# A change to a kernel

A Trainium2 kernel in raw Bass. Each change is traced through the code before it is run; then its result is given, and at the end why.

## The inputs

From the reference program:

~~~python
kernel_name = 'mk_early_fusion_embed_d1_tok_img768_r4_3b362c'
~~~

The reference program's inputs, by name, type and shape:

~~~text
x: float32 [8, 3, 128, 128]
x_txt: int32 [8, 128]
itok_BS_0_4999: int32 [8, 128]
mask_BS_i0_1: int32 [8, 128]
pos_BS: int32 [8, 128]
L0_tok_patch_w: float32 [192, 3, 16, 16]
L0_tok_patch_b: float32 [192]
L0_tok_ln_g: float32 [192]
L0_tok_ln_b: float32 [192]
L0_tok_qkv_w: float32 [192, 576]
L0_tok_qkv_b: float32 [576]
L0_tok_proj_w: float32 [192, 192]
L0_tok_proj_b: float32 [192]
L0_tok_ff1_w: float32 [192, 768]
L0_tok_ff1_b: float32 [768]
L0_tok_ff2_w: float32 [768, 192]
L0_tok_ff2_b: float32 [192]
L0_txt_word_table: float32 [30522, 192]
L0_txt_domain_table: float32 [1250, 128]
L0_txt_pos_table: float32 [128, 192]
L0_txt_type_table: float32 [2, 192]
L0_txt_proj_w: float32 [192, 128]
L0_txt_proj_b: float32 [192]
L0_txt_ln_gamma: float32 [192]
L0_txt_ln_beta: float32 [192]
L0_attn_ln1_g: float32 [192]
L0_attn_ln1_b: float32 [192]
L0_attn_attn_qkv_w: float32 [192, 576]
L0_attn_attn_qkv_b: float32 [576]
L0_attn_attn_proj_w: float32 [192, 192]
L0_attn_attn_proj_b: float32 [192]
L0_attn_ssm_qkv_w: float32 [192, 576]
L0_attn_ssm_qkv_b: float32 [576]
L0_attn_ssm_out_w: float32 [192, 192]
L0_attn_ssm_out_b: float32 [192]
L0_attn_ssm_ln_g: float32 [192]
L0_attn_ssm_ln_b: float32 [192]
L0_attn_out_w: float32 [192, 192]
L0_attn_out_b: float32 [192]
L0_attn_mlp_w1: float32 [192, 768]
L0_attn_mlp_b1: float32 [768]
L0_attn_mlp_w2: float32 [768, 192]
L0_attn_mlp_b2: float32 [192]
L0_attn_lnm_g: float32 [192]
L0_attn_lnm_b: float32 [192]
L0_ffn_gate_w: float32 [16, 192]
L0_ffn_shared_wg: float32 [2, 192, 768]
L0_ffn_shared_wu: float32 [2, 192, 768]
L0_ffn_shared_wd: float32 [2, 768, 192]
L0_ffn_wg: float32 [16, 192, 768]
L0_ffn_wu: float32 [16, 192, 768]
L0_ffn_wd: float32 [16, 768, 192]
~~~

## The kernel

This version passes the check below. Parts that the changes do not touch are left out, as marked.

~~~python
import numpy as np
import concourse.bass as bass
from concourse import mybir
from contextlib import ExitStack
F32 = mybir.dt.float32
I32 = mybir.dt.int32
U32 = mybir.dt.uint32
ALU = mybir.AluOpType
ACT = mybir.ActivationFunctionType
AX = mybir.AxisListType
B = 8
IMG = 64
TXT = 128
L = IMG + TXT
D = 192
KC = 2
DC = D // KC
FF = 768
FM = FF // 128
NH, DH = 12, 16
HG = NH // 4
NI = B * IMG
IT = NI // 128
PAIRS = B // 2
PT = 2 * L
TP = PT // 128
NT = PAIRS * TP
NTOK = B * L
QC = L // 2
E_R, E_S = 16, 2
NE = E_R + E_S
TOPK = 2
RT = (TOPK * NTOK + E_R * 127) // 128
NEG = -10000.0
WINDOW = 64
# ... lines 36 to 41 stand in the diff
                  ("tok_k_b", HG), ("tok_proj_b", KC), ("ln1_g", KC), ("ln1_b", KC), ("q_b", HG), ("k_b", HG),
                  ("q2_b", HG), ("k2_b", HG), ("attn_proj_b", KC), ("ssm_ln_g", KC), ("ssm_ln_b", KC),
                  ("lnm_g", KC), ("lnm_b", KC), ("mlp_b1", FM)]:
# ... lines 45 to 54 left out
def build(nc, a, out):
    ctx = ExitStack()
    with ctx:
        def sb(name, shape, dt=F32):
            return ctx.enter_context(nc.sbuf_tensor(name, shape, dt))
        def sem(name):
            return ctx.enter_context(nc.semaphore(name))
        ident = sb("ident", [128, 128])
        ones = sb("ones", [1, 512])
# ... lines 64 to 68 left out
        w_qk = sb("w_qk", [DC, 4, KC, HG * 128])
        w_v = sb("w_v", [DC, KC, 2 * D])
# ... lines 71 to 76 left out
        w_m1 = sb("w_m1", [DC, KC, FF])
        w_m2 = sb("w_m2", [128, FM, D])
        w_gate = sb("w_gate", [DC, KC, E_R])
        minus_half = sb("minus_half", [128, 4])
        phi_b = sb("phi_b", [128, 2 * HG])
# ... lines 82 to 90 stand in the diff
        ones_sq = sb("ones_sq", [128, 128])
# ... lines 92 to 97 stand in the diff
        PS = ctx.enter_context(nc.psum_tensor("PS", [128, 8, 512], F32))
        ld_const = sem("ld_const")
        ld_patch = sem("ld_patch")
        ld_tok = sem("ld_tok")
        ld_txt = sem("ld_txt")
        ld_attn = sem("ld_attn")
        ld_moe = sem("ld_moe")
        ld_idx = sem("ld_idx")
        gathered = [sem(f"gathered{b}") for b in range(B)]
        set_up = sem("set_up")
        vs = sem("dve_step")
        stored = sem("stored")
# ... lines 110 to 116 stand in the diff
            d_m d_cnt d_slot zeroed scattered
            e_up e_sg e_gu e_dn e_acc
            r_w0 r_w1 r_d0 r_d1 r_x0 r_x1 r_xT r_xe r_g r_sg r_u r_h r_y r_ye r_st0 r_st1 fetched0 fetched1 fetched2 final""".split()
        S = {n: sem(n) for n in names}
# ... lines 121 to 135 left out
        zA = tb("zA", [128, IT, D])
# ... lines 137 to 149 left out
        words = tb("words", [128, B, D])
# ... lines 151 to 160 left out
        x3 = sb("x3", [128, NT, D])
        w_sgu = sb("w_sgu", [DC, E_S, 2, KC, FF])
        w_sdn = sb("w_sdn", [128, E_S, FM, D])
# ... lines 164 to 176 stand in the diff
        nm = tb2("nm", [QC, 2, 2])
        pb = tb2("pb", [QC, 2, SQ + 1])
        pts = tb2("pts", [QC + 1, 2, 3 * QC])
        lin = tb2("lin", [QC, 2, L + QC])
        aoT = tb2("aoT", [128, 2, HG, PT])
        slT = tb2("slT", [DC, KC, PT])
# ... lines 183 to 189 stand in the diff
        def tb3(name, shape, dt=F32):
            return scr3.enter_context(nc.sbuf_tensor(name, shape, dt))
        lg = tb3("lg", [128, NT, E_R])
        r1 = tb3("r1", [128, 4, NT])
        mask = tb3("mask", [128, NT, E_R])
        before = tb3("before", [128, NT, E_R])
        count = tb3("count", [128, E_R])
# ... lines 197 to 219 left out
        def col(name, i=0, n=128):
            return cols[0:n, COLS[name] + i:COLS[name] + i + 1]
        def row(name, n=D):
            return rows[0:1, ROWS[name]:ROWS[name] + n]
# ... lines 224 to 241 left out
        def _(sp):
# ... lines 243 to 248 left out
            for dst, name in ((pe_tab, "pe_tab"), (w_tff1, "w_tff1"), (w_tff2, "w_tff2"), (w_tq, "w_tq"),
                              (w_tk, "w_tk"), (w_tv, "w_tv"), (w_tproj, "w_tproj")):
                sp.dma_start(dst[:, :, :], a[name]).then_inc(ld_tok, 16)
            sp.dma_start(w_qk[:, :, :, :], a["w_qk"]).then_inc(ld_attn, 16)
            for dst, name in ((rank, "rank"), (w_v, "w_v"), (w_aproj, "w_aproj"), (w_sout, "w_sout"),
                              (w_out, "w_out"), (w_m1, "w_m1"), (w_m2, "w_m2"), (w_gate, "w_gate")):
                sp.dma_start(dst[:, :, :], a[name]).then_inc(ld_attn, 16)
            sp.dma_start(causal[:, :], a["causal"]).then_inc(ld_attn, 16)
            for dst, name in ((keep, "keep"), (pick_sum, "pick_sum"), (head_rows, "head_rows")):
                sp.dma_start(dst[:, :], a[name]).then_inc(ld_attn, 16)
            for dst, name in ((earlier, "earlier"), (steps, "steps"), (tile_no, "tile_no")):
                sp.dma_start(dst[:, :], a[name]).then_inc(ld_moe, 16)
# ... lines 261 to 268 stand in the diff
                sp.dma_start(w_sdn[:, e, :, :], a["shared_wd"][e]).then_inc(ld_moe, 16)
            sp.wait_ge(S["d_slot"], 1)
            sp.wait_ge(S["scattered"], 16 * TOPK * NT)
            def load(i, n, j):
                static = isinstance(i, int)
                if not static or i >= 2:
                    sp.wait_ge(S["r_u"], i - 1)
                at = slice(i, i + 1) if static else bass.ds(i, 1)
                e = sp.value_load(expert[0:1, at], min_val=0, max_val=E_R - 1)
                for k, name in enumerate(("wg", "wu")):
                    sp.dma_start(w_rgu[:, j, k, :, :], a[name][bass.ds(e, 1)].rearrange("o p c n -> p (o c) n")).then_inc(S[f"r_w{j}"], 16)
# ... lines 280 to 283 left out
            for s in range(3):
                sp.wait_ge(S["final"], 4 * (s + 1))
                for t in range(4 * s, 4 * s + 4):
                    p, t = divmod(t, TP)
                    if t == 0:
                        for k in range(2):
                            sp.dma_start(out[2 * p + k, 0:IMG, :], acc[IMG * k:IMG * k + IMG, TP * p, :]).then_inc(stored, 16)
                    else:
                        sp.dma_start(out[2 * p + t - 1, IMG:L, :], acc[:, TP * p + t, :]).then_inc(stored, 16)
            sp.wait_ge(stored, 16 * 2 * B)
        @block.gpsimd
        def _(pool):
            pool.memset(ones[:, :], 1.0).then_inc(set_up, 1)
            pool.memset(minus_half[:, :], -0.5).then_inc(set_up, 1)
# ... lines 298 to 304 stand in the diff
            for b in range(B):
                for j, (dst, table) in enumerate(((words, "word_table"), (types, "type_table"), (poss, "pos_table"),
                                                  (dom, "domain_table"))):
                    pool.indirect_dma_start(dst[:, b, :], None, a[table],
                                            bass.IndirectOffsetOnAxis(ap=ids[:, j, b:b + 1].bitcast(U32), axis=0)
                                            ).then_inc(gathered[b], 16)
                if b == 3:
                    for i in range(IT):
                        pool.wait_ge(S["a_ve"], i + 1)
                        pool.tensor_tensor(rs[:, i:i + 1], ve[:, i:i + 1], minus_half[:, 0:1], ALU.pow).then_inc(S["a_rs"], 1)
            for b in range(B):
                pool.wait_ge(gathered[b], 64)
                pool.tensor_tensor(types[:, b, :], types[:, b, :], poss[:, b, :], ALU.add).then_inc(S["t_tp"], 1)
            pool.wait_ge(ld_txt, 48)
            def text_gain(b):
                pool.wait_ge(S["t_z"], b + 1)
                pool.tensor_tensor(zT_[:, b % 2, :], zT_[:, b % 2, :], gam_txt[:, :], ALU.mult).then_inc(S["t_g"], 1)
                pool.wait_ge(S["t_g"], b + 1)
                pool.tensor_tensor(h_sb[:, IT + b, :], zT_[:, b % 2, :], bet_txt[:, :], ALU.add).then_inc(S["h_txt"], 1)
            for b in range(B):
                pool.wait_ge(S["t_ve"], b + 1)
                pool.tensor_tensor(rsT[:, b:b + 1], veT[:, b:b + 1], minus_half[:, 0:1], ALU.pow).then_inc(S["t_rs"], 1)
# ... lines 327 to 363 stand in the diff
                    bb, g = divmod(n, HG)
                    pool.wait_ge(S["b_rc"], it * (8 * HG) + (4 * n + 4))
                    o, d = (x[:, n % 2, :].rearrange("p (y s) -> p y s", y=2) for x in (o_raw, o_rec))
                    pool.tensor_tensor(aoT[:, :, g, IMG * bb:IMG * bb + IMG], o[:, :, 0:IMG], d[:, :, 0:IMG], ALU.mult)
                    pool.tensor_tensor(aoT[:, :, g, 128 + TXT * bb:128 + TXT * bb + TXT], o[:, :, IMG:L], d[:, :, IMG:L],
                                       ALU.mult).then_inc(S["b_ao"], 1)
                for u in range(2 * NH):
                    bb, h = divmod(u, NH)
                    if u >= 2:
                        pool.wait_ge(S["b_att"], it * (2 * NH) + (u - 1))
                    pool.tensor_tensor(qx[:, u % 2, :, :], qk[:, 0:3:2, h // 4, L * bb:L * bb + L],
                                       head_rows[:, h % 4:h % 4 + 1].rearrange("p (a b) -> p a b", a=1).broadcast_to([128, 2, L]),
                                       ALU.mult).then_inc(S["b_qx"], 1)
                    if u >= 12 and u % 4 == 0:
                        scale_group(u // 4 - 3)
                for n in range(2 * HG - 3, 2 * HG):
# ... lines 380 to 391 stand in the diff
                for k in range(TOPK):
                    pool.indirect_dma_start(x_slots, bass.IndirectOffsetOnAxis(ap=slot[:, k, t:t + 1].bitcast(U32), axis=0),
                                            x3[:, t, :], None).then_inc(S["scattered"], 16)
            def store(i, n, j):
                pool.wait_ge(S["r_ye"], i + 3)
                at = slice(i, i + 1) if isinstance(i, int) else bass.ds(i, 1)
                pool.dma_start(y_tiles[at].rearrange("o p d -> p o d"), ys[:, j:j + 1, :]).then_inc(S[f"r_st{j}"], 16)
# ... lines 399 to 407 left out
        def _(act):
            act.wait_ge(ld_const, 48)
            act.wait_ge(S["a_zT"], IT)
            for c in range(KC):
                act.activation(xT[:, c, :], PS[0:DC, 4 + c, :], ACT.Identity, bias=col("tok_ln_b", c, DC),
                               scale=col("tok_ln_g", c, DC)).then_inc(S["a_xg"], 1)
# ... lines 414 to 418 left out
            def gelu_tanh(base):
                for m in range(FM):
                    bank = m % 4 if base == 0 else 2 + m % 4
# ... lines 422 to 441 left out
            for i in range(IT):
                act.wait_ge(S["a_sub"], i + 1)
                act.activation(pA[:, i % 2, :, :], pA[:, i % 2, :, :], ACT.Exp).then_inc(S["a_exp"], 1)
# ... lines 445 to 447 left out
                act.activation(ptA[:, :, :].rearrange("p h q -> p (h q)"),
                               PS[0:IMG, 4:7, :].rearrange("p a b -> p (a b)"), ACT.Copy).then_inc(S["a_ptc"], 1)
# ... lines 450 to 484 stand in the diff
                        act.wait_ge(S["b_o"], it * (2 * NH) + (u - 1))
                    act.activation(pts[:, u % 2, :], PS[0:QC + 1, 3, 0:3 * QC], ACT.Copy).then_inc(S["b_ptc"], 1)
                def group_out(n):
# ... lines 488 to 490 left out
                    act.activation(o_raw[:, n % 2, :], PS[:, 5 + n % HG, 0:2 * L], ACT.Copy).then_inc(S["b_oc"], 1)
# ... lines 492 to 504 left out
                def gain(done, ready, dst, g_name, b_name, bank):
                    act.wait_ge(S[ready], it * TP + TP)
                    for c in range(KC):
# ... lines 508 to 519 stand in the diff
            def shared(e):
                with act.Fori(0, 3) as s:
# ... lines 522 to 553 left out
        def _(dve):
# ... lines 555 to 557 left out
            def link(ins, alone=False):
                links[0] += 1
                ins.then_inc(vs, 1)
                dve.wait_ge(vs, links[1] + links[0])
                if alone:
                    carry()
# ... lines 564 to 568 left out
            dve.tensor_scalar(phi_b[:, :], cols[:, COLS["q2_b"]:COLS["q2_b"] + 2 * HG], 1e-4, None, ALU.add)
# ... lines 570 to 607 left out
            def less_maximum(i):
                dve.wait_ge(S["a_s"], i + 1)
                sc = PS[:, 0:4, 0:HG * IMG].rearrange("p r (g k) -> p r g k", k=IMG)
                link(dve.reduce_max(mxA[:, :].rearrange("p (r g) -> p r g", r=4), sc, AX.X))
                if i >= 2:
                    dve.wait_ge(S["a_pT"], i - 1)
# ... lines 614 to 624 stand in the diff
                    dve.wait_ge(S["a_on"], i)
                link(dve.reciprocal(rcA[:, :].rearrange("p (h o) -> p h o", o=1), o[:, :, DH:DH + 1]))
                dve.tensor_tensor(oA[:, i, :, :], o[:, :, 0:DH],
                                  rcA[:, :].rearrange("p (h o) -> p h o", o=1).broadcast_to([128, NH, DH]), ALU.mult
                                  ).then_inc(S["a_on"], 1)
            for c in range(KC):
                dve.wait_ge(S["a_pj"], c + 1)
                dve.scalar_tensor_tensor(y1T[:, c, :], PS[0:DC, c, :], col("tok_proj_b", c, DC), xT[:, c, :],
                                         ALU.add, ALU.add).then_inc(S["a_x1"], 1)
            def norm(src, dst, v, r, done, n, arrive=None):
                for t in range(TP):
                    if arrive is not None:
                        link(arrive(t), True)
                    ins = dve.bn_stats(st[:, t, :], src(t))
                link(ins, True)
                for t in range(TP):
                    ins = dve.bn_aggr(mv[:, t, :], st[:, t, :])
                link(ins)
                dve.tensor_scalar(ve[:, 0:TP], mv[:, 0:TP, 1], 1e-5, None, ALU.add).then_inc(S[v], 1)
                dve.wait_ge(S[r], n + 1)
# ... lines 645 to 670 stand in the diff
                        dve.wait_ge(S["b_dn"], it * (2 * HG) + (n + 1))
                        if n >= 2:
                            dve.wait_ge(S["b_ao"], it * (2 * HG) + (n - 1))
                    at = slice(QC * quarter, QC * quarter + QC)
                    dve.reciprocal(o_rec[:, n % 2, at], PS[:, 4, at]).then_inc(S["b_rc"], 1)
                for u in range(2 * NH):
                    dve.wait_ge(S["b_s"], it * (2 * NH) + (u + 1))
# ... lines 678 to 693 left out
                dve.wait_ge(S["c_so"], it * TP + TP)
                dve.wait_ge(S["c_x3c"], it + 1)
                norm(lambda t: PS[:, t, 0:D], lambda t: z[:, t, :], "c_ve1", "c_rs1", "c_z1", it)
                for c in range(KC):
                    dve.wait_ge(S["c_pj"], it * KC + (c + 1))
# ... lines 699 to 717 stand in the diff
                return v.rearrange("p (t o) -> p t o", o=1).broadcast_to([128, NT, E_R])
            logits = PS[:, 2, 0:NT * E_R].rearrange("p (t e) -> p t e", e=E_R)
            link(dve.reduce_max(r1[:, 0, :], logits, AX.X))
            dve.tensor_tensor(lg[:, :, :], logits, over(r1[:, 0, :]), ALU.subtract).then_inc(S["c_ls"], 1)
# ... lines 722 to 725 left out
            for k in range(TOPK):
                top, first, hot = r1[:, 2 + k, :], r1[:, 0, :], chosen[:, k, :, :]
# ... lines 728 to 745 left out
            for t in range(NT):
                dst = before[:, t + 1, :] if t + 1 < NT else count[:, :]
# ... lines 748 to 782 left out
            def routed_sum(s):
                dve.wait_ge(S[f"fetched{s}"], 16 * TOPK * 4)
                dve.wait_ge(S["e_acc"], 4 + NT + 4 * (s + 1))
                for t in range(4 * s, 4 * s + 4):
                    for k in range(TOPK):
                        ins = dve.scalar_tensor_tensor(acc[:, t, :], yg[k][:, t, :], weight[:, k, t:t + 1], acc[:, t, :],
# ... lines 789 to 803 left out
        def _(pe):
            def accumulate(dst, pairs):
                for k, (lhs, rhs) in enumerate(pairs):
                    mm = pe.matmul(dst, lhs, rhs, start=(k == 0), stop=(k == len(pairs) - 1))
                return mm
# ... lines 809 to 864 left out
            def img_scores(i):
                if i >= 1:
                    pe.wait_ge(S["a_sub"], i)
                for w in range(2):
                    at = 128 * i + IMG * w
                    for r in range(4):
                        for g in range(HG):
                            mm = pe.matmul(PS[IMG * w:IMG * w + IMG, r, IMG * g:IMG * g + IMG],
# ... lines 873 to 875 left out
            def img_turn_outputs(i):
                pe.wait_ge(S["a_on"], i + 1)
                for c in range(KC):
                    mm = pe.transpose(PS[0:DC, 7, 256 + 128 * c:384 + 128 * c],
# ... lines 880 to 885 left out
            for i in range(IT):
# ... lines 887 to 891 left out
                for k in range(NH):
                    mm = pe.transpose(PS[0:IMG, 4 + k // 4, 128 * (k % 4):128 * (k % 4) + 128], pA[:, i % 2, k, :],
# ... lines 894 to 899 left out
                for w in range(2):
                    for k in range(NH):
                        h = 4 * (k % HG) + k // HG
                        mm = pe.matmul(PS[IMG * w:IMG * w + IMG, 7, (DH + 1) * h:(DH + 1) * (h + 1)],
                                       ptA[:, k, IMG * w:IMG * w + IMG], tv[:, 2 * i + w, h, :], start=True, stop=True)
                mm.then_inc(S["a_o"], 1)
            img_turn_outputs(IT - 1)
            pe.wait_ge(S["a_at"], IT)
            for c in range(KC):
# ... lines 909 to 915 stand in the diff
                    pe.wait_ge(S["h_img"], i - 1)
                at = slice(128 * i, 128 * i + 128)
                dst = PS[:, 6 + i % 2, :]
                for k, (lhs, rhs) in enumerate([(h1T[:, m, at], w_tff2[:, m, :]) for m in range(FM)]
                                               + [(ones[:, 0:128], row("tok_ff2_b"))]):
                    pe.matmul(dst[:, 0:D], lhs, rhs, start=(k == 0), stop=False)
# ... lines 922 to 929 stand in the diff
                        pe.wait_ge(S[ready], it * TP + (t + 1))
# ... lines 931 to 965 stand in the diff
                    pe.wait_ge(S["b_qx"], it * (2 * NH) + (u + 1))
                    if u >= 2:
                        pe.wait_ge(S["b_cp"], it * (2 * NH) + (u - 1))
                    for q, at, k, n in ((1, 0, QC, QC), (1, QC, 0, QC + 1), (0, Q0, 0, QC)):
                        mm = pe.matmul(PS[0:QC, u % 2, at:at + n], qx[:, u % 2, 0, QC * q:QC * q + QC],
                                       qk[:, 1, g, seq + k:seq + k + n], start=True, stop=True)
                    mm.then_inc(S["b_s"], 1)
                    if u >= 1:
                        pe.wait_ge(S["b_lin"], it * (2 * NH) + u)
                    for k in range(2):
                        mm = pe.matmul(PS[0:QC, 2, L * k:L * k + L - QC * k], qk[:, 3, g, seq + QC * k:seq + QC * k + QC],
                                       qx[:, u % 2, 1, QC * k:L], start=True, stop=True)
                    mm.then_inc(S["b_att"], 1)
                def turn(u):
# ... lines 980 to 982 left out
                    for at, src in ((0, Q0), (QC, QC), (2 * QC, 0)):
                        mm = pe.transpose(PS[0:QC + 1, 3, at:at + QC], pb[:, u % 2, src:src + QC + 1], ident[0:QC, 0:QC])
                    mm.then_inc(S["b_pT"], 1)
                def values(u):
                    bb, h = divmod(u, NH)
# ... lines 988 to 995 left out
                    for k in range(2):
                        mm = pe.matmul(o[:, L + QC * k:2 * L], va[0:QC, 2 * bb + k, 1, h, :], lin[:, u % 2, L * k:L * k + L - QC * k],
# ... lines 998 to 1017 left out
                tiles = [slice(128 * t, 128 * t + 128) for t in range(TP)]
                pe.wait_ge(S["b_ao"], it * (2 * HG) + 2 * HG)
                for t in range(TP):
                    accumulate(PS[:, t, 0:D], [(aoT[:, 1, g, tiles[t]], w_sout[:, g, :]) for g in range(HG)]
                               + [(ones[:, 0:128], row("ssm_out_b"))]).then_inc(S["c_so"], 1)
                for c in range(KC):
# ... lines 1024 to 1045 stand in the diff
                                [(x3T[:, c, 128 * t:128 * t + 128], w_gate[:, c, :]) for c in range(KC)])
            mm.then_inc(S["c_lg"], 1)
            pe.wait_ge(ld_moe, 16 * (3 + 3 * E_S))
# ... lines 1049 to 1053 left out
            def shared(e):
                with pe.Fori(0, 3) as s:
                    x = x3T[:, :, bass.ds(s * 512, 512)]
                    for m in range(FM):
                        n = e * 3 * FM + m
                        pe.wait_ge(S["e_gu"], s * FM + (n + 1))
                        for k in range(2):
                            mm = accumulate(PS[:, 2 * k + m % 2, :],
# ... lines 1062 to 1071 left out
            def turn_tokens(n, j):
                pe.wait_ge(S[f"r_x{j}"], n * 16 + 16)
                for c in range(KC):
                    mm = pe.transpose(PS[0:DC, 6 + j, 128 * c:128 * c + 128], xs[:, j, DC * c:DC * c + DC], ident[:, :])
# ... lines 1076 to 1083 left out
            def up(i, n, j):
# ... lines 1085 to 1087 left out
                for k, (done, read) in enumerate((("r_g", "r_sg"), ("r_u", "r_h"))):
                    if not static or i >= 1:
                        pe.wait_ge(S[read], i)
                    for m in range(FM):
                        mm = accumulate(PS[:, 2 * k + m // 4, 128 * (m % 4):128 * (m % 4) + 128],
                                        [(w_rgu[:, j, k, c, 128 * m:128 * m + 128], xt[:, j, c, :]) for c in range(KC)])
                    mm.then_inc(S[done], 1)
                if not static or i + 1 < RT:
                    turn_tokens(n + j, 1 - j)
                if not static or i >= 1:
                    down(i - 1, n - 1 + j, 1 - j)
# ... lines 1099 to 1105 stand in the diff
        return np.ascontiguousarray(w.reshape(-1, p, w.shape[-1]).transpose(1, 0, 2))
    def spread(w):
        o = np.zeros(w.shape[:-1] + (NH, 32), f)
        o[..., :DH] = w.reshape(w.shape[:-1] + (NH, DH))
# ... lines 1110 to 1187 left out
~~~

## The check

Each version is built for the chip and then run in the instruction-level simulator with its race detector on. The run must end, and the outputs must be finite and agree with the reference within bounds. A version can fail by a data race, a semaphore race, a deadlock, NaN or inf, wrong values, a read of memory that it has not written, or a refusal by the build. The simulator fills memory that was never written with NaN and refuses most reads of bytes that still belong to an earlier tile.

## Change 1, to the kernel above

~~~diff
--- before.py
+++ after.py
@@ -36,6 +36,8 @@
 SQ = 3 * QC + 1
 Q0 = 2 * QC + 1
 HS = 32
+PROJECTIONS = ((2, 0, 3), (3, 0, 2), (2, 1, 3), (3, 1, 7), (0, 0, 6), (1, 0, 3), (0, 1, 7), (2, 2, 3), (3, 2, 7),
+               (1, 1, 2), (0, 2, 3), (1, 2, 7))
 COLS = {}
 _c = 0
 for _name, _n in [("tok_ln_g", KC), ("tok_ln_b", KC), ("tok_ff1_b", FM), ("tok_ff2_b", KC), ("tok_q_b", HG),
@@ -82,9 +84,9 @@
         zeros = sb("zeros", [128, D])
         carrier = sb("carrier", [128, 1])
         carrier_p = sb("carrier_p", [128, 1])
-        h_sb = sb("h_sb", [128, IT + B + 2, D])
+        h_sb = sb("h_sb", [128, IT + B, D])
         acc = sb("acc", [128, NT, D])
-        x3T = sb("x3T", [DC, KC, NTOK])
+        x3T = sb("x3T", [DC, KC, NTOK + PT])
         chosen = sb("chosen", [128, TOPK, NT, E_R])
         weight = sb("weight", [128, TOPK, NT])
         earlier = sb("earlier", [128, 128])
@@ -92,6 +94,10 @@
         steps = sb("steps", [128, NT])
         tile_no = sb("tile_no", [1, RT])
         st = sb("st", [128, TP, 6])
+        st_in = sb("st_in", [128, IT + B, 6])
+        mv_in = sb("mv_in", [128, IT + B, 2])
+        ve_in = sb("ve_in", [128, IT + B])
+        rs_in = sb("rs_in", [128, IT + B])
         mv = sb("mv", [128, 4, 2])
         ve = sb("ve", [128, 4])
         rs = sb("rs", [128, 4])
@@ -110,7 +116,7 @@
         names = """patch_mm a_ve a_rs a_z a_zT a_xg a_x a_ff1 a_h a_ff2 a_y a_mm a_q a_k a_vmm a_v a_s a_sub a_exp
             a_pT a_ptc a_o a_on a_oT a_at a_pj a_x1 a_hmm h_img
             t_tp t_dT t_dc t_pm t_ve t_rs t_z t_g h_txt
-            b_hp b_ve1 b_rs1 b_x b_ve2 b_rs2 b_z b_zT b_xn b_mm b_q b_k b_r b_e b_clip b_phi b_vmm b_v b_vs b_vc b_s b_att
+            p_ve1 p_rs1 p_x p_ve2 p_rs2 p_z p_zT p_xn b_xc b_mm b_q b_k b_r b_e b_clip b_phi b_vmm b_v b_vs b_vc b_s b_att
             b_cp b_nm b_ex b_pT b_ptc b_qx b_lin b_o b_oc b_dn b_rc b_ao
             c_so c_ve1 c_rs1 c_z1 c_z1T c_sl c_pj c_u c_mm c_x2 c_ve2 c_rs2 c_z2 c_z2T c_m c_ff1 c_h c_ff2 c_hx c_h2
             c_ve3 c_rs3 c_x3 c_x3T c_x3s c_lg c_ls c_ex c_cw c_x3c
@@ -164,13 +170,12 @@
         scr2 = ExitStack()
         def tb2(name, shape, dt=F32):
             return scr2.enter_context(nc.sbuf_tensor(name, shape, dt))
-        hp = tb2("hp", [128, TP, D])
-        xl = tb2("xl", [128, TP, D])
         z = tb2("z", [128, TP, D])
         xnT = tb2("xnT", [DC, KC, PT])
         qk = tb2("qk", [128, 4, HG, PT])
         hT = tb2("hT", [128, FM, PT])
-        o_raw, o_rec, ee = hT[:, 0:2, :], hT[:, 2:4, :], hT[:, 4:6, :]
+        o_raw, o_rec = hT[:, 0:2, :], hT[:, 2:4, :]
+        ee = tb2("ee", [128, 2, PT])
         va = tb2("va", [QC + 1, 4, 2, NH, HS])
         qx = tb2("qx", [128, 2, 2, L])
         sm = tb2("sm", [QC, 2, SQ + 1])
@@ -183,7 +188,6 @@
         uT = slT
         x2 = tb2("x2", [128, TP, D])
         hx = tb2("hx", [128, TP, D])
-        zn = tb2("zn", [128, TP, D])
         mT = tb2("mT", [DC, KC, PT])
         scr2.close()
         scr3 = ExitStack()
@@ -261,8 +265,7 @@
             sp.wait_ge(set_up, 3)
             sp.dma_start(x_slots.rearrange("(i p) d -> p i d", p=128),
                          zeros[:, :].rearrange("p (o d) -> p o d", o=1).broadcast_to([128, RT, D])).then_inc(S["zeroed"], 16)
-            sp.wait_ge(S["h_img"], IT)
-            sp.wait_ge(S["h_txt"], B)
+            sp.wait_ge(S["p_zT"], 3)
             for e in range(E_S):
                 sp.dma_start(w_sgu[:, e, 0, :, :], a["shared_wg"][e]).then_inc(ld_moe, 16)
                 sp.dma_start(w_sgu[:, e, 1, :, :], a["shared_wu"][e]).then_inc(ld_moe, 16)
@@ -298,7 +301,7 @@
             pool.wait_ge(set_up, 2)
             pool.memset(zeros[:, :], 0.0)
             pool.memset(ones_sq[:, :], 1.0)
-            pool.memset(h_sb[:, IT + B:IT + B + 2, :], 0.0)
+            pool.memset(x3T[:, :, NTOK:NTOK + PT], 0.0)
             pool.memset(tv[:, :, :, DH:DH + 1], 1.0).then_inc(set_up, 1)
             pool.dma_start(ids[:, :, :], a["ids"]).then_inc(ld_idx, 16)
             pool.wait_ge(ld_idx, 16)
@@ -327,37 +330,38 @@
                 if b >= 1:
                     text_gain(b - 1)
             text_gain(B - 1)
+            for n, at in enumerate((slice(IT, IT + B), slice(0, IT))):
+                for v, r in (("p_ve1", "p_rs1"), ("p_ve2", "p_rs2")):
+                    pool.wait_ge(S[v], n + 1)
+                    pool.tensor_tensor(rs_in[:, at], ve_in[:, at], minus_half[:, 0:1].broadcast_to([128, at.stop - at.start]),
+                                       ALU.pow).then_inc(S[r], 1)
             pool.wait_ge(S["h_img"], IT)
-            pool.wait_ge(S["h_txt"], B)
-            def deviations(v, r, n):
-                pool.wait_ge(S[v], n + 1)
-                pool.tensor_tensor(rs[:, 0:TP], ve[:, 0:TP], minus_half[:, 0:TP], ALU.pow).then_inc(S[r], 1)
-            def fetch_pair(n):
-                pool.tensor_copy(hp[:, 0:1, :], h_sb[:, n:n + 1, :] if isinstance(n, int) else h_sb[:, bass.ds(n, 1), :]
-                                 ).then_inc(S["b_hp"], 1)
-                pool.tensor_copy(hp[:, 1:3, :], h_sb[:, IT:IT + 2, :] if isinstance(n, int) else h_sb[:, bass.ds(n * 2 + IT, 2), :]
-                                 ).then_inc(S["b_hp"], 1)
-                deviations("b_ve1", "b_rs1", n)
-                deviations("b_ve2", "b_rs2", n)
-            fetch_pair(0)
             pool.memset(va[:, :, :, :, DH:DH + 1], 1.0)
             pool.memset(va[:, :, :, :, DH + 1:HS], 0.0).then_inc(set_up, 1)
             pool.memset(sm[:, :, :], NEG).then_inc(set_up, 1)
             pool.memset(pb[:, :, Q0 - 1:Q0], 0.0)
             pool.memset(tiny[:, :], 1e-4).then_inc(set_up, 1)
+            pool.wait_ge(S["p_xn"], 3)
+            pool.tensor_copy(xnT[:, :, :], x3T[:, :, 0:PT]).then_inc(S["b_xc"], 1)
+            pool.wait_ge(ld_attn, 13 * 16)
+            def deviations(v, r, n):
+                pool.wait_ge(S[v], n + 1)
+                pool.tensor_tensor(rs[:, 0:TP], ve[:, 0:TP], minus_half[:, 0:TP], ALU.pow).then_inc(S[r], 1)
+            def phi(n, g):
+                for ty in (2, 3):
+                    at = n * (2 * HG) + (2 * g + ty - 1)
+                    pool.wait_ge(S["b_e"], at)
+                    pool.tensor_tensor(carrier_p[:, :], minus_half[:, 0:1], minus_half[:, 1:2], ALU.add)
+                    pool.tensor_scalar(ee[:, ty - 2, :], ee[:, ty - 2, :], 1.0, None, ALU.min).then_inc(S["b_clip"], 1)
+                    pool.wait_ge(S["b_clip"], at)
+                    pool.wait_ge(S["b_r"], at)
+                    pool.tensor_tensor(qk[:, ty, g, :], qk[:, ty, g, :], ee[:, ty - 2, :], ALU.add).then_inc(S["b_phi"], 1)
+            for g in range(HG):
+                phi(0, g)
             pool.sem_inc(S["c_x3c"], 1)
             with pool.Fori(0, PAIRS) as it:
-                pool.wait_ge(ld_attn, 13 * 16)
-                n = 0
-                for g in range(HG):
-                    for ty in (2, 3):
-                        pool.wait_ge(S["b_e"], it * (2 * HG) + (n + 1))
-                        pool.tensor_tensor(carrier_p[:, :], minus_half[:, 0:1], minus_half[:, 1:2], ALU.add)
-                        pool.tensor_scalar(ee[:, ty - 2, :], ee[:, ty - 2, :], 1.0, None, ALU.min).then_inc(S["b_clip"], 1)
-                        pool.wait_ge(S["b_clip"], it * (2 * HG) + (n + 1))
-                        pool.wait_ge(S["b_r"], it * (2 * HG) + (n + 1))
-                        pool.tensor_tensor(qk[:, ty, g, :], qk[:, ty, g, :], ee[:, ty - 2, :], ALU.add).then_inc(S["b_phi"], 1)
-                        n += 1
+                pool.wait_ge(S["b_vmm"], it * 4 + 4)
+                pool.tensor_copy(xnT[:, :, :], x3T[:, :, bass.ds(it * PT + PT, PT)]).then_inc(S["b_xc"], 1)
                 pool.wait_ge(S["b_q"], it * HG + HG)
                 pool.wait_ge(S["b_phi"], it * (2 * HG) + 2 * HG)
                 def scale_group(n):
@@ -380,12 +384,14 @@
                     scale_group(n)
                 deviations("c_ve1", "c_rs1", it)
                 deviations("c_ve2", "c_rs2", it)
-                pool.tensor_tensor(hx[:, :, :], hp[:, :, :], x2[:, :, :], ALU.add).then_inc(S["c_hx"], 1)
-                pool.wait_ge(S["c_hx"], it + 1)
-                fetch_pair(it + 1)
+                phi(it + 1, 0)
+                pool.tensor_tensor(hx[:, 0:1, :], h_sb[:, bass.ds(it, 1), :], x2[:, 0:1, :], ALU.add)
+                pool.tensor_tensor(hx[:, 1:TP, :], h_sb[:, bass.ds(it * 2 + IT, 2), :], x2[:, 1:TP, :], ALU.add).then_inc(S["c_hx"], 1)
+                phi(it + 1, 1)
                 deviations("c_ve3", "c_rs3", it)
                 pool.wait_ge(S["c_x3"], it * TP + TP)
                 pool.tensor_copy(x3[:, bass.ds(it * TP, TP), :], z[:, :, :]).then_inc(S["c_x3c"], 1)
+                phi(it + 1, 2)
             pool.wait_ge(S["d_slot"], 1)
             pool.wait_ge(S["zeroed"], 16)
             for t in range(NT):
@@ -450,35 +456,47 @@
                 if i >= 1:
                     outputs_out(i - 1)
             outputs_out(IT - 1)
+            def normalised_out(n, src, lo, hi):
+                act.wait_ge(S["p_zT"], n + 1)
+                first, count = src
+                for c in range(KC):
+                    seqs = x3T[:, c, 0:NTOK].rearrange("p (b s) -> p b s", s=L)
+                    ins = act.activation(seqs[:, first:first + count, lo:hi], PS[0:DC, c, :].rearrange("p (b s) -> p b s", b=count),
+                                         ACT.Identity, bias=col("ln1_b", c, DC), scale=col("ln1_g", c, DC))
+                ins.then_inc(S["p_xn"], 1)
+            normalised_out(0, (0, 4), IMG, L)
             gelu_tanh(FM)
+            normalised_out(1, (4, 4), IMG, L)
             for i in range(IT):
                 act.wait_ge(S["a_hmm"], i + 1)
                 act.activation(h_sb[:, i, :], PS[:, 6 + i % 2, 0:D], ACT.Copy).then_inc(S["h_img"], 1)
-            act.wait_ge(set_up, 6)
-            with act.Fori(0, PAIRS) as it:
-                act.wait_ge(S["b_zT"], it * TP + TP)
-                for c in range(KC):
-                    seq = xnT[:, c, :].rearrange("p (b s) -> p b s", b=2)
-                    for lo, hi, src in ((0, IMG, PS[0:DC, c, 0:128]), (IMG, L, PS[0:DC, c, 128:PT])):
-                        act.activation(seq[:, :, lo:hi], src.rearrange("p (b s) -> p b s", b=2), ACT.Identity,
-                                       bias=col("ln1_b", c, DC), scale=col("ln1_g", c, DC)).then_inc(S["b_xn"], 1)
-                for g in range(HG):
-                    act.wait_ge(S["b_mm"], it * (4 * HG) + (4 * g + 2))
-                    act.activation(qk[:, 1, g, :], PS[:, 1, 0:PT], ACT.Identity, bias=col("k_b", g)).then_inc(S["b_k"], 1)
-                    for ty, bias in ((2, "q2_b"), (3, "k2_b")):
-                        act.wait_ge(S["b_r"], it * (2 * HG) + (2 * g + ty - 1))
-                        if g >= 1:
-                            act.wait_ge(S["b_phi"], it * (2 * HG) + (2 * (g - 1) + ty - 1))
-                        act.activation(ee[:, ty - 2, :], PS[:, ty, 0:PT], ACT.Exp, bias=col(bias, g)).then_inc(S["b_e"], 1)
+            normalised_out(2, (0, B), 0, IMG)
+            def projection_out(n, j):
+                ty, g, bank = PROJECTIONS[j]
+                if ty == 1:
+                    act.wait_ge(S["b_mm"], n * len(PROJECTIONS) + (j + 1))
+                    act.activation(qk[:, 1, g, :], PS[:, bank, 0:PT], ACT.Identity, bias=col("k_b", g)).then_inc(S["b_k"], 1)
+                elif ty >= 2:
+                    act.wait_ge(S["b_r"], n * (2 * HG) + (2 * g + ty - 1))
+                    if g >= 1:
+                        act.wait_ge(S["b_phi"], n * (2 * HG) + (2 * (g - 1) + ty - 1))
+                    act.activation(ee[:, ty - 2, :], PS[:, bank, 0:PT], ACT.Exp, bias=col(("q2_b", "k2_b")[ty - 2], g)
+                                   ).then_inc(S["b_e"], 1)
+            def values_out(n):
                 for k in range(4):
-                    act.wait_ge(S["b_vmm"], it * 4 + (k + 1))
+                    act.wait_ge(S["b_vmm"], n * 4 + (k + 1))
                     act.activation(va[0:QC, k, :, :, 0:DH].rearrange("p t h e -> p (t h) e"),
                                    PS[0:QC, 4 + k % 2, 0:2 * D].rearrange("p (h e) -> p h e", e=DH), ACT.Copy
                                    ).then_inc(S["b_v"], 1)
                 for bb in range(2):
-                    act.wait_ge(S["b_vs"], it * 2 + (bb + 1))
+                    act.wait_ge(S["b_vs"], n * 2 + (bb + 1))
                     act.activation(va[QC:QC + 1, 2 * bb, 0, :, :].rearrange("p h e -> p (h e)"), PS[QC:QC + 1, 6 + bb, 0:NH * HS],
                                    ACT.Copy).then_inc(S["b_vc"], 1)
+            act.wait_ge(set_up, 6)
+            for j in range(len(PROJECTIONS)):
+                projection_out(0, j)
+            values_out(0)
+            with act.Fori(0, PAIRS) as it:
                 def weights_out(u):
                     act.wait_ge(S["b_pT"], it * (2 * NH) + (u + 1))
                     if u >= 2:
@@ -508,12 +526,19 @@
                         act.activation(dst[:, c, :], PS[0:DC, bank + c, 0:PT], ACT.Identity, bias=col(b_name, c, DC),
                                        scale=col(g_name, c, DC)).then_inc(S[done], 1)
                 gain("c_sl", "c_z1T", slT, "ssm_ln_g", "ssm_ln_b", 4)
+                projection_out(it + 1, 0)
+                projection_out(it + 1, 1)
                 gain("c_m", "c_z2T", mT, "lnm_g", "lnm_b", 4)
+                for j in range(2, 6):
+                    projection_out(it + 1, j)
                 for m in range(FM):
                     act.wait_ge(S["c_ff1"], it * FM + (m + 1))
-                    act.activation(hT[:, m, :], PS[:, m % 4, 0:PT], ACT.Gelu, bias=col("mlp_b1", m)).then_inc(S["c_h"], 1)
+                    act.activation(hT[:, m, :], PS[:, m % 3, 0:PT], ACT.Gelu, bias=col("mlp_b1", m)).then_inc(S["c_h"], 1)
                 act.wait_ge(S["c_x3T"], it * TP + TP)
                 act.activation(x3T[:, :, bass.ds(it * PT, PT)], PS[0:DC, 0:KC, 0:PT], ACT.Copy).then_inc(S["c_x3s"], 1)
+                for j in range(6, len(PROJECTIONS)):
+                    projection_out(it + 1, j)
+                values_out(it + 1)
             act.wait_ge(S["c_ls"], 1)
             act.activation(lg[:, :, :], lg[:, :, :], ACT.Exp).then_inc(S["c_ex"], 1)
             act.wait_ge(S["c_cw"], 1)
@@ -614,11 +639,43 @@
                 dve.tensor_tensor(pA[:, i % 2, :, :].rearrange("p (r g) k -> p r g k", r=4), sc,
                                   mxA[:, :].rearrange("p (r g o) -> p r g o", r=4, o=1).broadcast_to([128, 4, HG, IMG]),
                                   ALU.subtract).then_inc(S["a_sub"], 1)
+            def tile_of(t):
+                return TP * t if t < IT else TP * ((t - IT) // 2) + 1 + (t - IT) % 2
+            def z_in(t):
+                return zA[:, t, :] if t < IT else words[:, t - IT, :]
+            def norm_statistics(src, tiles, done):
+                for t in tiles:
+                    ins = dve.bn_stats(st_in[:, t, :], src(t))
+                link(ins)
+                for t in tiles:
+                    ins = dve.bn_aggr(mv_in[:, t, :], st_in[:, t, :])
+                link(ins)
+                at = slice(tiles[0], tiles[-1] + 1)
+                dve.tensor_scalar(ve_in[:, at], mv_in[:, at, 1], 1e-5, None, ALU.add).then_inc(S[done], 1)
+            def norm_apply(src, dst, tiles, n, ready, done):
+                dve.wait_ge(S[ready], n + 1)
+                for t in tiles:
+                    dve.tensor_scalar(dst(t), src(t), mv_in[:, t, 0:1], rs_in[:, t:t + 1], ALU.subtract, ALU.mult
+                                      ).then_inc(S[done], 1)
+            def in_h(t):
+                return h_sb[:, t, :]
+            def in_acc(t):
+                return acc[:, tile_of(t), :]
+            text_tiles, image_tiles = range(IT, IT + B), range(IT)
             less_maximum(0)
             for i in range(IT):
                 if i + 1 < IT:
                     dve.wait_ge(S["a_sub"], i + 1)
                     less_maximum(i + 1)
+                if i == 0:
+                    dve.wait_ge(S["h_txt"], B)
+                    norm_statistics(in_h, text_tiles, "p_ve1")
+                elif i == 1:
+                    norm_apply(in_h, in_acc, text_tiles, 0, "p_rs1", "p_x")
+                    dve.wait_ge(S["p_x"], B)
+                    norm_statistics(in_acc, text_tiles, "p_ve2")
+                elif i == 2:
+                    norm_apply(in_acc, z_in, text_tiles, 0, "p_rs2", "p_z")
                 dve.wait_ge(S["a_o"], i + 1)
                 o = PS[:, 7, 0:NH * (DH + 1)].rearrange("p (h e) -> p h e", e=DH + 1)
                 if i >= 1:
@@ -645,26 +702,30 @@
                 for t in range(TP):
                     dve.tensor_scalar(dst(t), src(t), mv[:, t, 0:1], rs[:, t:t + 1], ALU.subtract, ALU.mult
                                       ).then_inc(S[done], 1)
-            def prepare_pair(n):
-                dve.wait_ge(S["b_hp"], n * 2 + 2)
-                norm(lambda t: hp[:, t, :], lambda t: xl[:, t, :], "b_ve1", "b_rs1", "b_x", n)
-                dve.wait_ge(S["b_x"], n * TP + TP)
-                norm(lambda t: xl[:, t, :], lambda t: zn[:, t, :], "b_ve2", "b_rs2", "b_z", n)
-            prepare_pair(0)
+            dve.wait_ge(S["h_img"], IT)
+            norm_statistics(in_h, image_tiles, "p_ve1")
+            norm_apply(in_h, in_acc, image_tiles, 1, "p_rs1", "p_x")
+            dve.wait_ge(S["p_x"], B + IT)
+            norm_statistics(in_acc, image_tiles, "p_ve2")
+            norm_apply(in_acc, z_in, image_tiles, 1, "p_rs2", "p_z")
+            def projection_out(n, j):
+                ty, g, bank = PROJECTIONS[j]
+                if ty == 1:
+                    return
+                dve.wait_ge(S["b_mm"], n * len(PROJECTIONS) + (j + 1))
+                if ty == 0:
+                    dve.tensor_scalar(qk[:, 0, g, :], PS[:, bank, 0:PT], col("q_b", g), DH ** -0.5, ALU.add, ALU.mult
+                                      ).then_inc(S["b_q"], 1)
+                else:
+                    dve.tensor_scalar(qk[:, ty, g, :], PS[:, bank, 0:PT], phi_b[:, HG * (ty - 2) + g:HG * (ty - 2) + g + 1], 1e-4,
+                                      ALU.add, ALU.max).then_inc(S["b_r"], 1)
             dve.wait_ge(set_up, 6)
             dve.wait_ge(ld_attn, 13 * 16)
+            for j in range(len(PROJECTIONS)):
+                projection_out(0, j)
             straight = links[0]
             with dve.Fori(0, PAIRS) as it:
                 links[0], links[1] = 0, it * LINKS_PER_PAIR + straight
-                for g in range(HG):
-                    dve.wait_ge(S["b_mm"], it * (4 * HG) + (4 * g + 1))
-                    dve.tensor_scalar(qk[:, 0, g, :], PS[:, 0, 0:PT], col("q_b", g), DH ** -0.5, ALU.add, ALU.mult
-                                      ).then_inc(S["b_q"], 1)
-                    for ty in (2, 3):
-                        dve.wait_ge(S["b_mm"], it * (4 * HG) + (4 * g + ty + 1))
-                        dve.tensor_scalar(qk[:, ty, g, :], PS[:, ty, 0:PT], phi_b[:, HG * (ty - 2) + g:HG * (ty - 2) + g + 1], 1e-4,
-                                          ALU.add, ALU.max
-                                          ).then_inc(S["b_r"], 1)
                 def group_reciprocals(i):
                     n, quarter = divmod(i, 4)
                     if quarter == 0:
@@ -699,19 +760,25 @@
                     dve.wait_ge(S["c_sl"], it * KC + (c + 1))
                     dve.scalar_tensor_tensor(uT[:, c, :], PS[0:DC, 6 + c, 0:PT], col("attn_proj_b", c, DC), slT[:, c, :],
                                              ALU.add, ALU.add).then_inc(S["c_u"], 1)
+                projection_out(it + 1, 0)
+                projection_out(it + 1, 1)
                 def x2_tile(t):
                     dve.wait_ge(S["c_mm"], it * TP + (t + 1))
-                    return dve.tensor_tensor(x2[:, t, :], PS[:, t, 0:D], xl[:, t, :], ALU.add)
+                    return dve.tensor_tensor(x2[:, t:t + 1, :], PS[:, t:t + 1, 0:D], acc[:, bass.ds(it * TP + t, 1), :], ALU.add)
                 norm(lambda t: x2[:, t, :], lambda t: z[:, t, :], "c_ve2", "c_rs2", "c_z2", it, x2_tile)
-                prepare_pair(it + 1)
+                for j in range(2, 7):
+                    projection_out(it + 1, j)
                 dve.wait_ge(S["c_hx"], it + 1)
                 def h2_tile(t):
                     dve.wait_ge(S["c_ff2"], it * TP + (t + 1))
                     return dve.tensor_tensor(acc[:, bass.ds(it * TP + t, 1), :], PS[:, 4 + t:5 + t, 0:D], hx[:, t:t + 1, :], ALU.add)
                 norm(lambda t: acc[:, bass.ds(it * TP + t, 1), :], lambda t: z[:, t:t + 1, :],
                      "c_ve3", "c_rs3", "c_x3", it, h2_tile)
+                for j in range(7, len(PROJECTIONS)):
+                    projection_out(it + 1, j)
                 assert links[0] == LINKS_PER_PAIR, links
             dve.wait_ge(S["c_x3c"], PAIRS + 1)
+            dve.wait_ge(S["b_phi"], (PAIRS + 1) * 2 * HG)
             links[0], links[1] = 0, straight + PAIRS * LINKS_PER_PAIR
             dve.wait_ge(S["c_lg"], 1)
             def over(v):
@@ -909,7 +976,17 @@
                 accumulate(PS[0:DC, c, :], [(w_tproj[:, k, DC * c:DC * c + DC], aTA[:, k, :]) for k in range(KC)]
                            ).then_inc(S["a_pj"], 1)
             pe.wait_ge(S["a_x1"], KC)
+            def turn_text(n):
+                pe.wait_ge(S["p_z"], 4 * n + 4)
+                if n >= 1:
+                    pe.wait_ge(S["p_xn"], n)
+                for c in range(KC):
+                    for b in range(4 * n, 4 * n + 4):
+                        mm = pe.transpose(PS[0:DC, c, 128 * (b % 4):128 * (b % 4) + 128], words[:, b, DC * c:DC * c + DC], ident[:, :])
+                mm.then_inc(S["p_zT"], 1)
+            turn_text(0)
             tok_up(y1T, FM, 2)
+            turn_text(1)
             pe.wait_ge(S["a_h"], 2 * FM)
             for i in range(IT):
                 if i >= 2:
@@ -922,8 +999,47 @@
                 for c in range(KC):
                     mm = pe.matmul(dst[:, DC * c:DC * c + DC], y1T[:, c, at], ident[0:DC, 0:DC], start=False, stop=(c == KC - 1))
                 mm.then_inc(S["a_hmm"], 1)
+            pe.wait_ge(S["p_z"], B + IT)
+            pe.wait_ge(S["p_xn"], 2)
+            for c in range(KC):
+                for i in range(IT):
+                    mm = pe.transpose(PS[0:DC, c, 128 * i:128 * i + 128], zA[:, i, DC * c:DC * c + DC], ident[:, :])
+            mm.then_inc(S["p_zT"], 1)
+            def project(n, j):
+                ty, g, bank = PROJECTIONS[j]
+                for i in range(j):
+                    if PROJECTIONS[i][2] == bank:
+                        read = i
+                if bank in [x[2] for x in PROJECTIONS[:j]]:
+                    used_by(n, read)
+                accumulate(PS[:, bank, 0:PT], [(w_qk[:, ty, c, 128 * g:128 * g + 128], xnT[:, c, :]) for c in range(KC)]
+                           ).then_inc(S["b_mm"], 1)
+            def used_by(n, j):
+                ty, g, _ = PROJECTIONS[j]
+                if ty <= 1:
+                    pe.wait_ge(S[("b_q", "b_k")[ty]], n * HG + (g + 1))
+                else:
+                    pe.wait_ge(S["b_e"], n * (2 * HG) + (2 * g + ty - 1))
+            def project_values(n):
+                for k in range(4):
+                    if k >= 2:
+                        pe.wait_ge(S["b_v"], n * 4 + (k - 1))
+                    accumulate(PS[0:QC, 4 + k % 2, 0:2 * D],
+                               [(xnT[:, c, QC * k:QC * k + QC], w_v[:, c, :]) for c in range(KC)]
+                               + [(ones[:, 0:QC], row("v_b", 2 * D))]).then_inc(S["b_vmm"], 1)
+                pe.wait_ge(S["b_v"], n * 4 + 4)
+                for j in (9, 10, 11):
+                    used_by(n, j)
+                for bb in range(2):
+                    pe.matmul(PS[QC:QC + 1, 6 + bb, 0:NH * HS], ones_sq[0:QC, 0:1],
+                              va[0:QC, 2 * bb + 1, 0, :, :].rearrange("p h e -> p (h e)"), start=True, stop=True
+                              ).then_inc(S["b_vs"], 1)
             pe.wait_ge(set_up, 6)
             pe.wait_ge(ld_attn, 13 * 16)
+            pe.wait_ge(S["b_xc"], 1)
+            for j in range(len(PROJECTIONS)):
+                project(0, j)
+            project_values(0)
             with pe.Fori(0, PAIRS) as it:
                 def turned(z, ready, done, bank):
                     for t in range(TP):
@@ -931,35 +1047,7 @@
                         for c in range(KC):
                             mm = pe.transpose(PS[0:DC, bank + c, 128 * t:128 * t + 128], z(t)[:, DC * c:DC * c + DC], ident[:, :])
                         mm.then_inc(S[done], 1)
-                turned(lambda t: zn[:, t, :], "b_z", "b_zT", 0)
-                pe.wait_ge(S["b_xn"], it * 4 + 4)
-                for g in range(HG):
-                    for ty in range(4):
-                        if g >= 1:
-                            if ty == 0:
-                                pe.wait_ge(S["b_q"], it * HG + g)
-                            elif ty == 1:
-                                pe.wait_ge(S["b_k"], it * HG + g)
-                            else:
-                                pe.wait_ge(S["b_e"], it * (2 * HG) + (2 * g + ty - 3))
-                                pe.wait_ge(S["b_r"], it * (2 * HG) + (2 * g + ty - 3))
-                        accumulate(PS[:, ty, 0:PT], [(w_qk[:, ty, c, 128 * g:128 * g + 128], xnT[:, c, :]) for c in range(KC)]
-                                   ).then_inc(S["b_mm"], 1)
-                for k in range(4):
-                    if k >= 2:
-                        pe.wait_ge(S["b_v"], it * 4 + (k - 1))
-                    accumulate(PS[0:QC, 4 + k % 2, 0:2 * D],
-                               [(xnT[:, c, QC * k:QC * k + QC], w_v[:, c, :]) for c in range(KC)]
-                               + [(ones[:, 0:QC], row("v_b", 2 * D))]).then_inc(S["b_vmm"], 1)
-                pe.wait_ge(S["b_q"], it * HG + HG)
-                pe.wait_ge(S["b_k"], it * HG + HG)
-                pe.wait_ge(S["b_e"], it * (2 * HG) + 2 * HG)
                 pe.wait_ge(S["b_phi"], it * (2 * HG) + 2 * HG)
-                pe.wait_ge(S["b_v"], it * 4 + 4)
-                for bb in range(2):
-                    pe.matmul(PS[QC:QC + 1, 6 + bb, 0:NH * HS], ones_sq[0:QC, 0:1],
-                              va[0:QC, 2 * bb + 1, 0, :, :].rearrange("p h e -> p (h e)"), start=True, stop=True
-                              ).then_inc(S["b_vs"], 1)
                 def scores(u):
                     bb, h = divmod(u, NH)
                     g, seq = h // 4, L * bb
@@ -1024,22 +1112,39 @@
                     accumulate(PS[0:DC, 6 + c, 0:PT], [(w_aproj[:, g, DC * c:DC * c + DC], aoT[:, 0, g, :]) for g in range(HG)]
                                ).then_inc(S["c_pj"], 1)
                 turned(lambda t: z[:, t, :], "c_z1", "c_z1T", 4)
+                pe.wait_ge(S["b_xc"], it + 2)
+                project(it + 1, 0)
+                project(it + 1, 1)
                 pe.wait_ge(S["c_u"], it * KC + KC)
                 for t in range(TP):
+                    if t == 2:
+                        used_by(it + 1, 1)
                     accumulate(PS[:, t, 0:D], [(uT[:, c, tiles[t]], w_out[:, c, :]) for c in range(KC)]
                                + [(ones[:, 0:128], row("out_b"))]).then_inc(S["c_mm"], 1)
+                project(it + 1, 2)
+                project(it + 1, 3)
                 turned(lambda t: z[:, t, :], "c_z2", "c_z2T", 4)
+                project(it + 1, 4)
+                project(it + 1, 5)
                 pe.wait_ge(S["c_m"], it * KC + KC)
                 for m in range(FM):
-                    if m >= 4:
-                        pe.wait_ge(S["c_h"], it * FM + (m - 3))
-                    accumulate(PS[:, m % 4, 0:PT], [(w_m1[:, c, 128 * m:128 * m + 128], mT[:, c, :]) for c in range(KC)]
+                    if m >= 3:
+                        pe.wait_ge(S["c_h"], it * FM + (m - 2))
+                    accumulate(PS[:, m % 3, 0:PT], [(w_m1[:, c, 128 * m:128 * m + 128], mT[:, c, :]) for c in range(KC)]
                                ).then_inc(S["c_ff1"], 1)
+                project(it + 1, 6)
                 pe.wait_ge(S["c_h"], it * FM + FM)
                 for t in range(TP):
+                    if t == 2:
+                        used_by(it + 1, 4)
                     accumulate(PS[:, 4 + t, 0:D], [(hT[:, m, tiles[t]], w_m2[:, m, :]) for m in range(FM)]
                                + [(ones[:, 0:128], row("mlp_b2"))]).then_inc(S["c_ff2"], 1)
+                project(it + 1, 7)
+                project(it + 1, 8)
                 turned(lambda t: z[:, t, :], "c_x3", "c_x3T", 0)
+                for j in range(9, len(PROJECTIONS)):
+                    project(it + 1, j)
+                project_values(it + 1)
                 pe.wait_ge(S["c_x3s"], it + 1)
             for t in range(NT):
                 mm = accumulate(PS[:, 2, E_R * t:E_R * t + E_R],
@@ -1099,7 +1204,7 @@
             in_order(up)(pe, 1, 2)
             down(RT - 1, (RT - 1) // 2, (RT - 1) % 2)
             shared(1)
-LINKS_PER_PAIR = 16
+LINKS_PER_PAIR = 12
 def layout(i):
     f = np.float32
     def chunks(w, p):
~~~

### Trace

1. Hunks in order.
   - `PROJECTIONS`: 12 (type, group, bank) entries on banks 3, 2, 7 and 6.
   - `h_sb` loses two tiles. `x3T` gains PT columns. `st_in/mv_in/ve_in/rs_in` are new.
   - `p_*` and `b_xc` replace the old `b_hp`..`b_xn`.
   - `hp, xl, zn` go, and `ee` leaves `hT`.
   - SP waits `p_zT` 3.
   - Pool: pad memset on `x3T`, batched powers, `xnT` copy, `phi`, split `hx`.
   - ACT: `normalised_out`, `projection_out`, `values_out`.
   - DVE: `norm_statistics/norm_apply` among the attention trips, normalised rows kept in `acc`, projections threaded through the pair.
   - PE: `turn_text`, `project`, `used_by`, `project_values`; ff1 on `m % 3`.
   - `LINKS_PER_PAIR` 16 to 12.

2. Space. Persistent: -1536 (`h_sb`) +3072 (`x3T`) +288 +96 +48 +48 = +2016 bytes. Second scratch: -6912 +3072 = -3840. The total cannot be formed because allocations are left out; growth is small.

3. Text norm in the prologue. DVE at i=0 does `wait_ge(S["h_txt"], B)`. Can this block Pool? Pool's text loop needs `t_ve` and `t_z` from DVE. No DVE text work is printed after this point, so it lies in the left-out lines before `less_maximum(0)`, which the diff does not touch. Pool then serves `p_ve1` (8 tiles) and `p_ve2` for n=0, then n=1. DVE at i=1 waits `p_rs1` 1 and at i=2 `p_rs2` 1, in the same order. `minus_half[:, 0:1].broadcast_to(...)` gives [128,8] and [128,4]; all operands are SBUF.

4. RAW inside DVE. `link` waits after the last `bn_stats` and the last `bn_aggr`; the `acc` reads follow `wait_ge(S["p_x"], B)`, and later `B + IT`. The `alone` carry is not used here, but `less_maximum` also links without it, and the wait itself orders the read. `tile_of(4), tile_of(5)` = 1, 2; `tile_of(11)` = 3*3+1+1 = 11; images land on 0, 3, 6, 9. These match `acc[:, it*TP+t]`.

5. Turns in the prologue. `turn_text(0)` writes banks 0 and 1 after `a_x1` says DVE has read them. `tok_up(..., 2)` uses 2 to 5. `turn_text(1)` waits `p_xn` 1, which ACT gives before `gelu_tanh(FM)`. The image turn waits `p_xn` 2. ACT reads (4,128) into columns 64:192 and (8,64) into 0:64 of 192-wide sequences, so `x3T` 0:1536 is fully written before Pool's `p_xn` 3. The pad 1536:1920 is memset by Pool, and its only early reader is Pool.

6. SP loads `w_sgu` after `p_zT` 3. Is this weaker than `h_img` and `h_txt`? The third increment follows `p_z` 12; DVE reached that through `h_img` IT and `h_txt` B. The third turn also ends the last reads of `zA` and `words`. It is stronger, and covers reuse of those bytes.

7. Could the Pool memsets of `va`, `sm`, `pb` hit live first-scratch bytes? They follow `h_img` IT, by which `words` has been turned (PE orders `turn_text(1)` before `a_hmm`). Only `zA` is still live. `x3` (9216), `w_sgu` (24576) and `w_sdn` (9216) are declared between the two scratch groups; the old SP wait before loading `w_sgu` suggests they reuse first-scratch bytes, which would place `va` about 79 KB past that base, beyond an early `zA`. The stack closing lines are left out, so this stays a residual doubt. `xnT` itself is written only after `p_xn` 3.

8. First projection round. Banks 3 and 2 were freed by `a_h`; 6 and 7 by `h_img`, carried by `p_xn` 3 and `b_xc` 1. Reuses:
   - j=2 waits `b_e` 1
   - j=5 waits `b_e` 3
   - j=6 waits `b_e` 4
   - j=7 waits `b_k` 1
   - j=8 waits `b_q` 2
   - j=9 waits `b_e` 2
   - j=10 waits `b_e` 5
   - j=11 waits `b_e` 6

   Increment order: types 2 and 3 come at j=0, 1, 2, 3, 7, 8, so `2*g+ty-1` = 1..6. `b_q` comes at j=4, 6, 10 and `b_k` at j=5, 9, 11. The counts match. ACT reads after `b_r`, so `b_e` also covers DVE's read. `set_up` still reaches 6.

9. Threaded banks inside a pair.
   - Projections 0 and 1 (banks 3, 2): bank 2's `c_so` was read before `c_z1`, which `turned` waited for.
   - `c_mm` t=2 rewrites bank 2 after `used_by(it+1, 1)`.
   - Projections 3 and 4 take banks 7 and 6 after `c_u`.
   - ff1 on 0 to 2: `c_z2` covers the x2 reads; m=3 waits `c_h` 1 for m=0, the right distance.
   - ff2 t=2 on bank 6 waits `b_q` of j=4.
   - x3 turn on 0 and 1 and projection 9 on 2 follow `c_h` FM.
   - Values on 4 and 5 follow `c_x3`, so DVE has read ff2.
   - The `b_vs` rows on 6 and 7 follow j=9, 10, 11.
   - Next trip: scores on 0 and 1 follow `c_x3s`; bank 2 follows `b_k`, bank 3 `b_q`.

   No bank is overwritten early.

10. Is there a cycle in the new order? PE's `c_mm` t=2 needs ACT's j=1, which needs DVE's j=1; both precede their x2 work. ACT's j=2 needs `b_phi` 1 of the new pair: Pool's `phi(it+1,0)`, behind `c_ve2`. DVE raises `c_ve2` once the three `c_mm` arrive. PE's j=5 needs ACT's j=2, behind `gain("c_m")`, behind the z2 turn that PE did before j=4. DVE's j=6 waits `b_mm` 7, issued after ff1; ff1 needs only ACT, already past j=5. Pool's `phi(it+1,1)` needs `b_e` 4 before `c_ve3`, satisfied by ACT's j=3. ACT's j=7 needs `b_r` 5, which DVE gives after `c_x3`; PE's j=10 then proceeds. Pool's last `phi` follows ACT's j=8. No cycle.

11. `xnT` reuse. Pool overwrites it after `b_vmm` it*4+4, the last matmul reading it for that pair; PE uses the copy after `b_xc` it+2. At it=3 the copy is 1536:1920, in bounds, zeros. ACT's x3 result goes to the current pair's columns, already copied. Pair it+1 is untouched.

12. Other overwrites. `ee` at group 0 of the next pair: ACT follows `b_mm`, which PE raised after waiting `b_phi` it*6+6. `qk` is rewritten after all scores, since PE is in program order and `qx` reads precede them. `x2` for the next pair follows `c_hx`. `hx` reads `h_sb` text after `p_ve1`, carrying DVE's `h_txt` B; `hx` is rewritten after `c_ve2`, when DVE's old reads have passed.

13. Links. Two norms of two links left the loop: 16 - 4 = 12. The remaining norms give 2 + 5 + 5 = 12, which would leave no other link in the pair; the assert checks this and the subtraction from the passing constant agrees.

14. The extra fifth projection and the third scratch. DVE waits `b_phi` 30 = 5*6 and `c_lg`, so Pool and PE are done with second scratch. ACT may still copy `b_vc` into `va`. Can DVE overwrite it? Before `c_ex` the printed writes are `r1` and `lg`, in the first 960 bytes; `z`, `xnT`, `qk`, `hT` and `ee` put `va` at 36096. Later work follows `c_ex`, after ACT's copies. Bank 2 for the logits was released by j=9.

15. Weighing: every new count, bank reuse and overwrite closes. The riskiest access is the reuse of `xnT`, closed by `pool.wait_ge(S["b_vmm"], it * 4 + 4)`; scratch aliasing and unseen space totals keep some doubt. The forecast is a pass.

Verdict before the run: it passes the check (chance of passing: 83 in 100).

### Result

The version passed the check.

## Why change 1 passed

A near version failed with a data race:

~~~text
RaceCondition: Single-core race (core 0)
WRITE(zA) without proper synchronization with prior op WRITE(w_sdn) that updates ld_moe to 144, but this WRITE only waited on ld_moe >= 0. The prior op is SDMA packets on HWDGE queue of SP (qSPDynamicHW) engines 0,1,2,3,4,5,6,7,8,9,10,11,12,13,14,15 (#37 on engine 0).
Prior Instruction I-92 :  SP DMACopy out=[dt.float32@w_sdn_set+1152:[[2304, 128], [1, 1152]]] in=[dt.float32@in_shared_wd_set+147456:[[1152, 128], [1, 1152]]] queue=qSPDynamicHW mode=Copy oob_is_err=True cce_op=AluOpType.bypass single_packet=False ant_dge_precooked=True  update:S[ld_moe]+=16
[cut]
~~~

From that version to this one:

~~~diff
--- before.py
+++ after.py
@@ -266,6 +266,5 @@
             sp.dma_start(x_slots.rearrange("(i p) d -> p i d", p=128),
                          zeros[:, :].rearrange("p (o d) -> p o d", o=1).broadcast_to([128, RT, D])).then_inc(S["zeroed"], 16)
-            sp.wait_ge(S["h_img"], IT)
-            sp.wait_ge(S["h_txt"], B)
+            sp.wait_ge(S["p_zT"], 3)
             for e in range(E_S):
                 sp.dma_start(w_sgu[:, e, 0, :, :], a["shared_wg"][e]).then_inc(ld_moe, 16)
@@ -780,4 +779,5 @@
                 assert links[0] == LINKS_PER_PAIR, links
             dve.wait_ge(S["c_x3c"], PAIRS + 1)
+            dve.wait_ge(S["b_phi"], (PAIRS + 1) * 2 * HG)
             links[0], links[1] = 0, straight + PAIRS * LINKS_PER_PAIR
             dve.wait_ge(S["c_lg"], 1)
~~~

The easiest place to break was the new life of `zA`. `z_in` makes the image `norm_apply` write `zA` after DVE's `dve.wait_ge(S["h_img"], IT)`, and PE then transposes it.

The near version still released SP's shared-weight loads with `sp.wait_ge(S["h_img"], IT)` and `sp.wait_ge(S["h_txt"], B)`. Nothing ordered that DMA against the later `zA` write. The message names the pair: WRITE(zA) against WRITE(w_sdn), whose update takes `ld_moe` to 144 = 16 * (3 + 6). So the two tensors share bytes.

Here `sp.wait_ge(S["p_zT"], 3)` holds the loads. The third increment sits on PE's last image transpose, after `pe.wait_ge(S["p_z"], B + IT)`; all `zA` writes and reads precede it. The rule, from the message, is that an SP DMA's write and a DVE write to shared bytes need a semaphore wait between them.

The other differing line, `dve.wait_ge(S["b_phi"], (PAIRS + 1) * 2 * HG)`, waits for 30. It puts DVE's third-scratch writes behind Pool's extra `phi` round on `qk` and `ee`, which PE's `c_lg` does not cover. The printed message shows no race there; omitting this line alone is not run.

On a chip. No chip run of this version is shown, and a pass in the simulator leaves that open.

The trace in hindsight. The forecast was right. Step 6 decided it: the third `p_zT` increment follows `p_z` 12 and ends the reads of `zA`. Step 7's doubt closes: the message shows `zA` overlapping `w_sdn`, whose span is 33792 to 43008 bytes past the base, so the 3072-byte `zA` ends below 46080, short of `va` at 43008 + 36096 = 79104. The passing build settles step 2's open space total. Step 3 placed the text work in left-out lines, and step 14 relied on left-out writes for "Later work follows `c_ex`".

To carry over. When a change gives a scratch buffer a later write and read, move the wait that frees its bytes for a DMA load to an increment after the new last access.
